# Field-pair tower rebuilt around four-field weight groups: a six-slot embedding ring, a quad-layout copy filled by DMA, accumulate-DMA folding of product halves, and two-group reductions

A Trainium2 kernel in raw Bass, reviewed for correctness before it was run.

## The reference

~~~python
import numpy as np
import jax
import jax.numpy as jnp
def _softmax(x, axis=-1):
    return jax.nn.softmax(x, axis=axis)
def _gelu(x):
    return jax.nn.gelu(x, approximate=True)
def _silu(x):
    return jax.nn.silu(x)
def _sigmoid(x):
    return jax.nn.sigmoid(x)
def _layernorm(x, axis=-1, eps=1e-05):
    m = jnp.mean(x, axis=axis, keepdims=True)
    v = jnp.var(x, axis=axis, keepdims=True)
    return (x - m) / jnp.sqrt(v + eps)
def _scatter_add(tgt, idx, src, axis=0):
    return tgt.at[idx].add(src)
def _segment_sum(src, seg, n):
    return jax.ops.segment_sum(src, seg, n)
kernel_name = 'mk_dlrm_tower_d1_rec_r8_87b1d5'
def setup_inputs(seed: int=0):
    np.random.seed(seed)
    _w = jnp.asarray
    def _rec_inputs():
        import jax
        import jax.numpy as jnp
        _tk = jax.random.key(seed)
        dense_ctx = jax.random.normal(jax.random.fold_in(_tk, 190), (512, 16), jnp.float32)
        ids = jnp.stack([jax.random.randint(jax.random.fold_in(_tk, 200 + f), (512,), 0, v, jnp.int32) for f, v in enumerate([12500, 1250, 1000, 1000, 1250, 1000, 1000, 12500, 1000, 125000, 1250, 1250, 1000, 1250, 1250, 125000, 12500, 12500, 125000, 12500, 1000, 1250, 1250, 1000, 1250, 1000, 12500, 1250, 1000, 12500, 1250, 1000, 1250, 1250, 1000, 1000, 1000, 1250, 1250, 1250])], axis=1)
        tbl_0 = 0.05 * jax.random.normal(jax.random.fold_in(_tk, 500 + 0), (12500, 64), jnp.float32)
        tbl_1 = 0.05 * jax.random.normal(jax.random.fold_in(_tk, 500 + 1), (1250, 64), jnp.float32)
        tbl_2 = 0.05 * jax.random.normal(jax.random.fold_in(_tk, 500 + 2), (1000, 64), jnp.float32)
        tbl_3 = 0.05 * jax.random.normal(jax.random.fold_in(_tk, 500 + 3), (1000, 64), jnp.float32)
        tbl_4 = 0.05 * jax.random.normal(jax.random.fold_in(_tk, 500 + 4), (1250, 64), jnp.float32)
        tbl_5 = 0.05 * jax.random.normal(jax.random.fold_in(_tk, 500 + 5), (1000, 64), jnp.float32)
        tbl_6 = 0.05 * jax.random.normal(jax.random.fold_in(_tk, 500 + 6), (1000, 64), jnp.float32)
        tbl_7 = 0.05 * jax.random.normal(jax.random.fold_in(_tk, 500 + 7), (12500, 64), jnp.float32)
        tbl_8 = 0.05 * jax.random.normal(jax.random.fold_in(_tk, 500 + 8), (1000, 64), jnp.float32)
        tbl_9 = 0.05 * jax.random.normal(jax.random.fold_in(_tk, 500 + 9), (125000, 64), jnp.float32)
        tbl_10 = 0.05 * jax.random.normal(jax.random.fold_in(_tk, 500 + 10), (1250, 64), jnp.float32)
        tbl_11 = 0.05 * jax.random.normal(jax.random.fold_in(_tk, 500 + 11), (1250, 64), jnp.float32)
        tbl_12 = 0.05 * jax.random.normal(jax.random.fold_in(_tk, 500 + 12), (1000, 64), jnp.float32)
        tbl_13 = 0.05 * jax.random.normal(jax.random.fold_in(_tk, 500 + 13), (1250, 64), jnp.float32)
        tbl_14 = 0.05 * jax.random.normal(jax.random.fold_in(_tk, 500 + 14), (1250, 64), jnp.float32)
        tbl_15 = 0.05 * jax.random.normal(jax.random.fold_in(_tk, 500 + 15), (125000, 64), jnp.float32)
        tbl_16 = 0.05 * jax.random.normal(jax.random.fold_in(_tk, 500 + 16), (12500, 64), jnp.float32)
        tbl_17 = 0.05 * jax.random.normal(jax.random.fold_in(_tk, 500 + 17), (12500, 64), jnp.float32)
        tbl_18 = 0.05 * jax.random.normal(jax.random.fold_in(_tk, 500 + 18), (125000, 64), jnp.float32)
        tbl_19 = 0.05 * jax.random.normal(jax.random.fold_in(_tk, 500 + 19), (12500, 64), jnp.float32)
        tbl_20 = 0.05 * jax.random.normal(jax.random.fold_in(_tk, 500 + 20), (1000, 64), jnp.float32)
        tbl_21 = 0.05 * jax.random.normal(jax.random.fold_in(_tk, 500 + 21), (1250, 64), jnp.float32)
        tbl_22 = 0.05 * jax.random.normal(jax.random.fold_in(_tk, 500 + 22), (1250, 64), jnp.float32)
        tbl_23 = 0.05 * jax.random.normal(jax.random.fold_in(_tk, 500 + 23), (1000, 64), jnp.float32)
        tbl_24 = 0.05 * jax.random.normal(jax.random.fold_in(_tk, 500 + 24), (1250, 64), jnp.float32)
        tbl_25 = 0.05 * jax.random.normal(jax.random.fold_in(_tk, 500 + 25), (1000, 64), jnp.float32)
        tbl_26 = 0.05 * jax.random.normal(jax.random.fold_in(_tk, 500 + 26), (12500, 64), jnp.float32)
        tbl_27 = 0.05 * jax.random.normal(jax.random.fold_in(_tk, 500 + 27), (1250, 64), jnp.float32)
        tbl_28 = 0.05 * jax.random.normal(jax.random.fold_in(_tk, 500 + 28), (1000, 64), jnp.float32)
        tbl_29 = 0.05 * jax.random.normal(jax.random.fold_in(_tk, 500 + 29), (12500, 64), jnp.float32)
        tbl_30 = 0.05 * jax.random.normal(jax.random.fold_in(_tk, 500 + 30), (1250, 64), jnp.float32)
        tbl_31 = 0.05 * jax.random.normal(jax.random.fold_in(_tk, 500 + 31), (1000, 64), jnp.float32)
        tbl_32 = 0.05 * jax.random.normal(jax.random.fold_in(_tk, 500 + 32), (1250, 64), jnp.float32)
        tbl_33 = 0.05 * jax.random.normal(jax.random.fold_in(_tk, 500 + 33), (1250, 64), jnp.float32)
        tbl_34 = 0.05 * jax.random.normal(jax.random.fold_in(_tk, 500 + 34), (1000, 64), jnp.float32)
        tbl_35 = 0.05 * jax.random.normal(jax.random.fold_in(_tk, 500 + 35), (1000, 64), jnp.float32)
        tbl_36 = 0.05 * jax.random.normal(jax.random.fold_in(_tk, 500 + 36), (1000, 64), jnp.float32)
        tbl_37 = 0.05 * jax.random.normal(jax.random.fold_in(_tk, 500 + 37), (1250, 64), jnp.float32)
        tbl_38 = 0.05 * jax.random.normal(jax.random.fold_in(_tk, 500 + 38), (1250, 64), jnp.float32)
        tbl_39 = 0.05 * jax.random.normal(jax.random.fold_in(_tk, 500 + 39), (1250, 64), jnp.float32)
        _rk = jax.random.fold_in(_tk, 7)
        W_top1 = 0.0354441 * jax.random.normal(jax.random.fold_in(_tk, 801), (796, 512), jnp.float32)
        W_top2 = 0.0441942 * jax.random.normal(jax.random.fold_in(_tk, 802), (512, 256), jnp.float32)
        W_top3 = 0.0625 * jax.random.normal(jax.random.fold_in(_tk, 803), (256, 1), jnp.float32)
        b_top1 = jnp.zeros((512,), jnp.float32)
        b_top2 = jnp.zeros((256,), jnp.float32)
        return (dense_ctx, ids, tbl_0, tbl_1, tbl_2, tbl_3, tbl_4, tbl_5, tbl_6, tbl_7, tbl_8, tbl_9, tbl_10, tbl_11, tbl_12, tbl_13, tbl_14, tbl_15, tbl_16, tbl_17, tbl_18, tbl_19, tbl_20, tbl_21, tbl_22, tbl_23, tbl_24, tbl_25, tbl_26, tbl_27, tbl_28, tbl_29, tbl_30, tbl_31, tbl_32, tbl_33, tbl_34, tbl_35, tbl_36, tbl_37, tbl_38, tbl_39, W_top1, b_top1, W_top2, b_top2, W_top3)
    dense_ctx, ids, tbl_0, tbl_1, tbl_2, tbl_3, tbl_4, tbl_5, tbl_6, tbl_7, tbl_8, tbl_9, tbl_10, tbl_11, tbl_12, tbl_13, tbl_14, tbl_15, tbl_16, tbl_17, tbl_18, tbl_19, tbl_20, tbl_21, tbl_22, tbl_23, tbl_24, tbl_25, tbl_26, tbl_27, tbl_28, tbl_29, tbl_30, tbl_31, tbl_32, tbl_33, tbl_34, tbl_35, tbl_36, tbl_37, tbl_38, tbl_39, W_top1, b_top1, W_top2, b_top2, W_top3 = _rec_inputs()
    def _L0_rec_setup():
        import jax, jax.numpy as jnp
        import numpy as np
        def _pair_indices(num_fields):
            i_idx, j_idx = np.triu_indices(num_fields, k=1)
            return (jnp.asarray(i_idx), jnp.asarray(j_idx))
        key = jax.random.key(seed)
        k1, k2 = jax.random.split(key)
        B, F, D = (256, 40, 64)
        P = F * (F - 1) // 2
        x = jax.random.normal(k1, (B, F, D), dtype=jnp.float32)
        W = jax.random.normal(k2, (P, D, D), dtype=jnp.float32) * (1.0 / np.sqrt(D))
        return {'x': x, 'W': W}
    _L0_rec_all = _L0_rec_setup()
    _L0_rec_in = {k: v for k, v in _L0_rec_all.items() if k in ('W',)}
    del _L0_rec_all
    return {'dense_ctx': dense_ctx, 'ids': ids, 'tbl_0': tbl_0, 'tbl_1': tbl_1, 'tbl_2': tbl_2, 'tbl_3': tbl_3, 'tbl_4': tbl_4, 'tbl_5': tbl_5, 'tbl_6': tbl_6, 'tbl_7': tbl_7, 'tbl_8': tbl_8, 'tbl_9': tbl_9, 'tbl_10': tbl_10, 'tbl_11': tbl_11, 'tbl_12': tbl_12, 'tbl_13': tbl_13, 'tbl_14': tbl_14, 'tbl_15': tbl_15, 'tbl_16': tbl_16, 'tbl_17': tbl_17, 'tbl_18': tbl_18, 'tbl_19': tbl_19, 'tbl_20': tbl_20, 'tbl_21': tbl_21, 'tbl_22': tbl_22, 'tbl_23': tbl_23, 'tbl_24': tbl_24, 'tbl_25': tbl_25, 'tbl_26': tbl_26, 'tbl_27': tbl_27, 'tbl_28': tbl_28, 'tbl_29': tbl_29, 'tbl_30': tbl_30, 'tbl_31': tbl_31, 'tbl_32': tbl_32, 'tbl_33': tbl_33, 'tbl_34': tbl_34, 'tbl_35': tbl_35, 'tbl_36': tbl_36, 'tbl_37': tbl_37, 'tbl_38': tbl_38, 'tbl_39': tbl_39, 'W_top1': W_top1, 'b_top1': b_top1, 'W_top2': W_top2, 'b_top2': b_top2, 'W_top3': W_top3, 'L0_rec_W': _L0_rec_in['W']}
def reference(dense_ctx, ids, tbl_0, tbl_1, tbl_2, tbl_3, tbl_4, tbl_5, tbl_6, tbl_7, tbl_8, tbl_9, tbl_10, tbl_11, tbl_12, tbl_13, tbl_14, tbl_15, tbl_16, tbl_17, tbl_18, tbl_19, tbl_20, tbl_21, tbl_22, tbl_23, tbl_24, tbl_25, tbl_26, tbl_27, tbl_28, tbl_29, tbl_30, tbl_31, tbl_32, tbl_33, tbl_34, tbl_35, tbl_36, tbl_37, tbl_38, tbl_39, W_top1, b_top1, W_top2, b_top2, W_top3, L0_rec_W):
    import jax
    import jax.numpy as jnp
    def _L0_rec_ref(x, W):
        import jax, jax.numpy as jnp
        import numpy as np
        def _pair_indices(num_fields):
            i_idx, j_idx = np.triu_indices(num_fields, k=1)
            return (jnp.asarray(i_idx), jnp.asarray(j_idx))
        B, F, D = x.shape
        i_idx, j_idx = _pair_indices(F)
        vi = x[:, i_idx, :]
        vj = x[:, j_idx, :]
        viW = jnp.einsum('bpd,pde->bpe', vi, W)
        out = jnp.einsum('bpe,bpe->bp', viW, vj)
        return out
    e = jnp.stack([tbl_0[ids[:, 0]], tbl_1[ids[:, 1]], tbl_2[ids[:, 2]], tbl_3[ids[:, 3]], tbl_4[ids[:, 4]], tbl_5[ids[:, 5]], tbl_6[ids[:, 6]], tbl_7[ids[:, 7]], tbl_8[ids[:, 8]], tbl_9[ids[:, 9]], tbl_10[ids[:, 10]], tbl_11[ids[:, 11]], tbl_12[ids[:, 12]], tbl_13[ids[:, 13]], tbl_14[ids[:, 14]], tbl_15[ids[:, 15]], tbl_16[ids[:, 16]], tbl_17[ids[:, 17]], tbl_18[ids[:, 18]], tbl_19[ids[:, 19]], tbl_20[ids[:, 20]], tbl_21[ids[:, 21]], tbl_22[ids[:, 22]], tbl_23[ids[:, 23]], tbl_24[ids[:, 24]], tbl_25[ids[:, 25]], tbl_26[ids[:, 26]], tbl_27[ids[:, 27]], tbl_28[ids[:, 28]], tbl_29[ids[:, 29]], tbl_30[ids[:, 30]], tbl_31[ids[:, 31]], tbl_32[ids[:, 32]], tbl_33[ids[:, 33]], tbl_34[ids[:, 34]], tbl_35[ids[:, 35]], tbl_36[ids[:, 36]], tbl_37[ids[:, 37]], tbl_38[ids[:, 38]], tbl_39[ids[:, 39]]], axis=1)
    z = _L0_rec_ref(e, L0_rec_W)
    z = z.reshape(z.shape[0], -1)
    h = jnp.concatenate([z, dense_ctx], axis=1)
    h = jnp.maximum(h @ W_top1 + b_top1, 0.0)
    h = jnp.maximum(h @ W_top2 + b_top2, 0.0)
    y = h @ W_top3
    return y
_drawn_inputs = setup_inputs
def setup_inputs(seed=0):
    import zlib
    import numpy as np
    out = dict(_drawn_inputs(seed))
    spreads = {'b_top1': (0.0, 0.1), 'b_top2': (0.0, 0.1)}
    factors = {'tbl_0': 2.694}
    for name, (base, spread) in spreads.items():
        noise = np.random.default_rng([zlib.crc32(name.encode()), seed]).standard_normal(out[name].shape)
        drawn = base * np.exp(spread * noise) if base else spread * noise
        out[name] = jnp.asarray(drawn.astype(out[name].dtype))
    for name, factor in factors.items():
        out[name] = (out[name] * factor).astype(out[name].dtype)
    return out
~~~

## The kernel before

This version passed the check below.

~~~python
from contextlib import ExitStack
import numpy as np
import concourse.bass as bass
from concourse import mybir
F32 = mybir.dt.float32
I32 = mybir.dt.int32
ALU = mybir.AluOpType
ACT = mybir.ActivationFunctionType
P = 128
BATCH = 512
BT = BATCH // P
FIELDS = 40
DIM = 64
DENSE = 16
PAIRS = FIELDS * (FIELDS - 1) // 2
KP = FIELDS // 2
SP_ = KP // 2
H1, H2 = 512, 256
BLOCKS = 4
PER_CHUNK = 16
FETCHED_AT = (0, 16)
LOOKED_UP = 2
CODE_RING = 7
G_RING = 4
W_RING = 12
P_RING = 4
STEPS = 3
def pair(i, j):
    return i * FIELDS - i * (i + 1) // 2 + j - i - 1
def plan_groups():
    groups = []
    for k in reversed(range(KP)):
        for M in range(k // 2 + 1, SP_):
            groups.append((k, [(i, (pair(i, 2 * m), pair(i, 2 * m + 1)), m)
                               for m in (2 * M, 2 * M + 1) for i in (2 * k, 2 * k + 1)]))
        if k % 2 == 0:
            own = [(2 * k, (None, pair(2 * k, 2 * k + 1)), k),
                   (2 * k + 3, (pair(2 * k + 2, 2 * k + 3), None), k + 1)]
            cross = [(i, (pair(i, 2 * k + 2), pair(i, 2 * k + 3)), k + 1) for i in (2 * k, 2 * k + 1)]
            groups.append((k, own + cross))
    groups.insert(3, groups.pop(0))
    return groups
GROUPS = plan_groups()
NG = len(GROUPS)
NU = NG // 2
CHUNKS = -(-NG // PER_CHUNK)
LAST_ROWS = 2 * (NG - PER_CHUNK * (CHUNKS - 1))
DENSE_AT = 32 * (BLOCKS - 1) + LAST_ROWS
AHEAD = 1
PARAMS_AT = 12
def arrival(k):
    return KP - 1 - k
def first_group(u):
    return next((n for n, (k, _) in enumerate(GROUPS) if arrival(k) >= u), NG)
SPLIT_FIRST = (0, 2, 3, 1)
FIRST = len(SPLIT_FIRST)
def place(u):
    return SPLIT_FIRST.index(u) if u < FIRST else u
def order():
    u = 0
    for n in range(NG):
        while u < KP and first_group(u) - AHEAD <= n:
            yield "fields", u
            u += 1
        yield "group", n
def table_split(rows):
    used = max(d for d in range(1, P + 1) if rows % d == 0)
    return used, rows // used
def tower_kernel(nc, w_units, ids, ids_by_field, tables, dense, w1, b1, w2, b2, w3, out):
    with ExitStack() as ctx:
        def sb(name, shape, dt=F32):
            return ctx.enter_context(nc.sbuf_tensor(name, shape, dt))
        def ps(name, shape, dt=F32):
            return ctx.enter_context(nc.psum_tensor(name, shape, dt))
        def sem(name):
            return ctx.enter_context(nc.semaphore(name))
        ids_sb = sb("ids_sb", [P, FIELDS * BT], I32)
        ident = sb("ident", [P, P])
        looked_up = [2 * (KP - 1 - u) + f for u in range(LOOKED_UP) for f in range(2)]
        splits = {f: table_split(tables[f].shape[0]) for f in looked_up}
        first_row = sb("first_row", [P, len(looked_up)], I32)
        first_row_f = sb("first_row_f", [P, len(looked_up)])
        halves = sb("halves", [P, 2 * (2 * PER_CHUNK - 1)])
        rows = sb("rows", [P, G_RING, BT, 2 * DIM])
        E = sb("E", [P, KP, BATCH])
        w_sb = sb("w_sb", [P, W_RING, BLOCKS * P])
        prod = sb("prod", [P, P_RING, BLOCKS, BATCH])
        scratch = prod[:].rearrange("p a b n -> p (a b n)")
        small, at = {}, 0
        for f in looked_up:
            used, c = splits[f]
            small[f] = scratch[0:used, at:at + c * DIM].rearrange("p (c n) -> p c n", c=c)
            at += c * DIM
        ids_wide = scratch[:, at:at + len(looked_up) * BATCH].bitcast(I32).rearrange(
            "p (f n) -> p f n", f=len(looked_up))
        at += len(looked_up) * BATCH
        codes = scratch[:, at:at + CODE_RING * BATCH].rearrange(
            "p (c n) -> p c n", c=CODE_RING)
        z = sb("z", [P, CHUNKS, BATCH])
        w1_sb = sb("w1_sb", [P, CHUNKS, H1])
        w2_sb = sb("w2_sb", [P, H1 // P, H2])
        w3_sb = sb("w3_sb", [P, H2 // P])
        b1_sb = sb("b1_sb", [P, H1 // P])
        b2_sb = sb("b2_sb", [P, H2 // P])
        y_sb = sb("y_sb", [1, BATCH])
        h1 = E[:, 0:H1 // P, :]
        h2 = E[:, H1 // P:H1 // P + H2 // P, :]
        ps_t = ps("ps_t", [P, STEPS, 2, BATCH])
        ps_e = ps("ps_e", [P, BATCH])
        ps_z = ps("ps_z", [P, BATCH])
        free = [(2 * NG + s) % STEPS for s in range(STEPS)]
        h1_bank = [ps_e[:], ps_t[:, free[0], 0, :], ps_t[:, free[0], 1, :], ps_t[:, free[1], 0, :]]
        h2_bank = [ps_t[:, free[1], 1, :], ps_t[:, free[2], 0, :]]
        y_bank = ps_t[:, free[2], 1, :]
        e_bank = [ps_e[:], ps_t[:, STEPS - 1, 0, :], ps_t[:, STEPS - 1, 1, :]] + [ps_e[:]] * (KP - 3)
        ids_loaded = sem("ids_loaded")
        params_loaded = sem("params_loaded")
        wide_loaded = [sem(f"wide_loaded{u}") for u in range(LOOKED_UP)]
        small_loaded = {f: sem(f"small_loaded{f}") for f in looked_up}
        first_row_ready = sem("first_row_ready")
        first_row_cast = sem("first_row_cast")
        code_ready = sem("code_ready")
        code_used = sem("code_used")
        ident_zeroed = sem("ident_zeroed")
        ident_ready = sem("ident_ready")
        halves_zeroed = sem("halves_zeroed")
        halves_ready = sem("halves_ready")
        rows_loaded = [sem(f"rows_loaded{i}") for i in range(G_RING)]
        transposed = sem("transposed")
        e_copied = sem("e_copied")
        w_loaded = [sem(f"w_loaded{i}") for i in range(W_RING)]
        step_done = sem("step_done")
        product_ready = sem("product_ready")
        group_reduced = sem("group_reduced")
        z_copied = sem("z_copied")
        z_tail_copied = sem("z_tail_copied")
        h1_summed = sem("h1_summed")
        h1_ready = sem("h1_ready")
        h2_summed = sem("h2_summed")
        h2_ready = sem("h2_ready")
        y_summed = sem("y_summed")
        y_ready = sem("y_ready")
        stored = sem("stored")
        code_list = [[(f, c) for c in range(max(splits[f][1] for f in looked_up[2 * u:2 * u + 2]))
                      for f in looked_up[2 * u:2 * u + 2] if c < splits[f][1]] for u in range(LOOKED_UP)]
        def wait_rows(eng, u):
            g = u - LOOKED_UP
            eng.wait_ge(rows_loaded[g % G_RING], 16 * 2 * BT * (g // G_RING + 1))
        block = ctx.enter_context(nc.Block())
        @block.sync
        def _(sp):
            sp.dma_start(ids_sb[:], ids).then_inc(ids_loaded, 16)
            for u in range(LOOKED_UP):
                sp.dma_start(ids_wide[:, 2 * u:2 * u + 2, :], ids_by_field[None, looked_up[2 * u]:looked_up[2 * u] + 2, :].
                             to_broadcast([P, 2, BATCH])).then_inc(wide_loaded[u], 16)
                for f in looked_up[2 * u:2 * u + 2]:
                    sp.dma_start(small[f], tables[f].rearrange("(p c) n -> p c n", p=splits[f][0])).then_inc(
                        small_loaded[f], 16)
            def load_params():
                for c in range(CHUNKS):
                    sp.dma_start(w1_sb[:, c, :], w1[c]).then_inc(params_loaded, 16)
                sp.dma_start(z[DENSE_AT:DENSE_AT + DENSE, CHUNKS - 1, :], dense).then_inc(params_loaded, 16)
                sp.dma_start(w2_sb[:], w2).then_inc(params_loaded, 16)
                sp.dma_start(w3_sb[:], w3).then_inc(params_loaded, 16)
                sp.dma_start(b1_sb[:], b1).then_inc(params_loaded, 16)
                sp.dma_start(b2_sb[:], b2).then_inc(params_loaded, 16)
            def load_weights(m):
                if m >= W_RING:
                    sp.wait_ge(step_done, 4 * (m - W_RING) + 4)
                sp.dma_start(w_sb[:, m % W_RING, :], w_units[m]).then_inc(w_loaded[m % W_RING], 16)
            for m in range(W_RING):
                load_weights(m)
            for kind, at in order():
                if kind == "fields":
                    if at == PARAMS_AT:
                        load_params()
                elif at % 2 == 1 and at // 2 + W_RING < NU:
                    load_weights(at // 2 + W_RING)
            sp.wait_ge(y_ready, 1)
            sp.dma_start(out, y_sb[:]).then_inc(stored, 16)
            sp.wait_ge(stored, 16)
        @block.gpsimd
        def _(pool):
            pool.memset(ident[:], 0.0).then_inc(ident_zeroed, 1)
            pool.wait_ge(ident_zeroed, 1)
            pool.affine_select(out=ident[:], in_=ident[:], compare_op=ALU.not_equal, fill=1.0, base=0,
                               pattern=[[-1, P]], channel_multiplier=1).then_inc(ident_ready, 1)
            for i, f in enumerate(looked_up):
                pool.iota(first_row[:, i:i + 1], pattern=[[0, 1]], base=0,
                          channel_multiplier=splits[f][1]).then_inc(first_row_ready, 1)
            pool.wait_ge(ids_loaded, 16)
            def gather(u):
                k = KP - 1 - u
                g = u - LOOKED_UP
                if g >= G_RING:
                    pool.wait_ge(transposed, g - G_RING + 1)
                for f in range(2):
                    for b in range(BT):
                        col = (2 * k + f) * BT + b
                        pool.indirect_dma_start(
                            rows[:, g % G_RING, b, f * DIM:(f + 1) * DIM], None, tables[2 * k + f],
                            bass.IndirectOffsetOnAxis(ap=ids_sb[:, col:col + 1], axis=0),
                        ).then_inc(rows_loaded[g % G_RING], 16)
            for u in range(LOOKED_UP, KP):
                gather(u)
        @block.scalar
        def _(act):
            def copy_fields(u):
                if u < LOOKED_UP:
                    act.wait_ge(code_used, sum(len(codes_of) for codes_of in code_list[:u + 1]))
                else:
                    act.wait_ge(transposed, u - LOOKED_UP + 1)
                act.activation(E[:, KP - 1 - u, :], e_bank[u], ACT.Copy).then_inc(e_copied, 1)
            def copy_z(c):
                if c < CHUNKS - 1:
                    act.wait_ge(group_reduced, PER_CHUNK * (c + 1))
                    act.activation(z[:, c, :], ps_z[:], ACT.Copy).then_inc(z_copied, 1)
                else:
                    act.wait_ge(group_reduced, NG)
                    top = 32 * (BLOCKS - 1)
                    act.activation(z[0:top, c, :], ps_z[0:top, :], ACT.Copy).then_inc(z_copied, 1)
            for u in SPLIT_FIRST:
                copy_fields(u)
            for kind, at in order():
                if kind == "fields":
                    if at >= FIRST:
                        copy_fields(at)
                elif at % 2 == 1 and (at - 1) % PER_CHUNK == 0 and at > 1:
                    copy_z(at // PER_CHUNK - 1)
            copy_z(CHUNKS - 1)
            act.wait_ge(params_loaded, 16 * (CHUNKS + 5))
            for m in range(H1 // P):
                act.wait_ge(h1_summed, m + 1)
                act.activation(h1[:, m, :], h1_bank[m], ACT.Relu, bias=b1_sb[:, m:m + 1]).then_inc(h1_ready, 1)
            for m in range(H2 // P):
                act.wait_ge(h2_summed, m + 1)
                act.activation(h2[:, m, :], h2_bank[m], ACT.Relu, bias=b2_sb[:, m:m + 1]).then_inc(h2_ready, 1)
            act.wait_ge(y_summed, 1)
            act.activation(y_sb[:], y_bank[0:1, :], ACT.Copy).then_inc(y_ready, 1)
        @block.vector
        def _(dve):
            dve.memset(halves[:], 0.0).then_inc(halves_zeroed, 1)
            mid = 2 * (PER_CHUNK - 1)
            dve.wait_ge(halves_zeroed, 1)
            dve.memset(halves[0:DIM, mid:mid + 1], 1.0).then_inc(halves_ready, 1)
            dve.memset(halves[DIM:P, mid + 1:mid + 2], 1.0).then_inc(halves_ready, 1)
            dve.wait_ge(first_row_ready, len(looked_up))
            dve.tensor_copy(first_row_f[:], first_row[:]).then_inc(first_row_cast, 1)
            dve.wait_ge(first_row_cast, 1)
            def encode(u):
                before = sum(len(codes_of) for codes_of in code_list[:u])
                dve.wait_ge(wide_loaded[u], 16)
                for j, (f, c) in enumerate(code_list[u], start=before):
                    if j >= CODE_RING:
                        dve.wait_ge(code_used, j - CODE_RING + 1)
                    used, i = splits[f][0], looked_up.index(f)
                    dve.tensor_scalar(codes[0:used, j % CODE_RING, :], ids_wide[0:used, i, :], float(c),
                                      first_row_f[0:used, i:i + 1], ALU.subtract, ALU.is_equal).then_inc(
                                          code_ready, 1)
            def multiply(n):
                slot = n % P_RING
                if n >= P_RING:
                    dve.wait_ge(group_reduced, n - P_RING + 1)
                blocks = GROUPS[n][1]
                for s in range(2):
                    m0, m1 = blocks[2 * s][2], blocks[2 * s + 1][2]
                    dve.wait_ge(e_copied, max(place(arrival(m)) for m in (m0, m1)) + 1)
                    dve.wait_ge(step_done, 2 * n + s + 1)
                    if m0 == m1:
                        multiplier = E[:, m0, None, :].to_broadcast([P, 2, BATCH])
                    else:
                        multiplier = E[:, m0:m0 + 2, :]
                    dve.tensor_tensor(prod[:, slot, 2 * s:2 * s + 2, :], ps_t[:, (2 * n + s) % STEPS, :, :], multiplier,
                                      ALU.mult).then_inc(product_ready, 1)
            for u in range(LOOKED_UP):
                encode(u)
            for n in range(NG):
                multiply(n)
            dve.wait_ge(group_reduced, NG)
            top = 32 * (BLOCKS - 1)
            dve.tensor_copy(z[top:top + LAST_ROWS, CHUNKS - 1, :],
                            ps_z[top:top + LAST_ROWS, :]).then_inc(z_tail_copied, 1)
        @block.tensor
        def _(pe):
            def look_up_fields(u):
                before = sum(len(codes_of) for codes_of in code_list[:u])
                for j, (f, c) in enumerate(code_list[u], start=before):
                    if u == 1 and j - before in FETCHED_AT:
                        transpose_fields(LOOKED_UP + FETCHED_AT.index(j - before))
                    if c == 0:
                        pe.wait_ge(small_loaded[f], 16)
                    pe.wait_ge(code_ready, j + 1)
                    half = f % 2 * DIM
                    last = pe.matmul(e_bank[u][half:half + DIM, :], small[f][:, c, :],
                                     codes[0:splits[f][0], j % CODE_RING, :],
                                     start=(c == 0), stop=(c == splits[f][1] - 1)).then_inc(code_used, 1)
            def transpose_fields(u):
                wait_rows(pe, u)
                if u >= 3:
                    pe.wait_ge(e_copied, u if u > 3 else 1)
                for b in range(BT):
                    last = pe.transpose(e_bank[u][:, b * P:(b + 1) * P], rows[:, (u - LOOKED_UP) % G_RING, b, :],
                                        ident[:])
                last.then_inc(transposed, 1)
            def products(n):
                m = n // 2
                if n % 2 == 0:
                    pe.wait_ge(w_loaded[m % W_RING], 16 * (m // W_RING + 1))
                k, blocks = GROUPS[n]
                pe.wait_ge(e_copied, max(place(arrival(i // 2)) for i, _, _ in blocks) + 1)
                for s in range(2):
                    step = 2 * n + s
                    if step == STEPS - 1:
                        pe.wait_ge(e_copied, FIRST)
                    if step >= STEPS:
                        pe.wait_ge(product_ready, step - STEPS + 1)
                    for j in range(2):
                        i = blocks[2 * s + j][0]
                        at, col = i % 2 * DIM, (n % 2 * 2 + s) * P
                        last = pe.matmul(ps_t[:, step % STEPS, j, :], w_sb[at:at + DIM, m % W_RING, col:col + P],
                                         E[at:at + DIM, i // 2, :], start=True, stop=True)
                    last.then_inc(step_done, 1)
            def reduce(n):
                pe.wait_ge(product_ready, 2 * n + 2)
                c, q = divmod(n, PER_CHUNK)
                if c >= 1 and q == 0:
                    pe.wait_ge(z_copied, c)
                at = 2 * (PER_CHUNK - 1 - q)
                for b in range(BLOCKS):
                    last = pe.matmul(ps_z[32 * b:32 * b + 32, :], halves[:, at:at + 32],
                                     prod[:, n % P_RING, b, :], start=(q == 0),
                                     stop=(q == PER_CHUNK - 1 or n == NG - 1))
                last.then_inc(group_reduced, 1)
            pe.wait_ge(ident_ready, 1)
            pe.wait_ge(halves_ready, 2)
            for u in range(LOOKED_UP):
                look_up_fields(u)
            for kind, at in order():
                if kind == "fields":
                    if at >= FIRST:
                        transpose_fields(at)
                else:
                    products(at)
                    if at > 1 and at % 2 == 1:
                        reduce(at - 3)
                        reduce(at - 2)
            pe.wait_ge(params_loaded, 16 * (CHUNKS + 5))
            pe.wait_ge(z_copied, CHUNKS - 1)
            pe.wait_ge(e_copied, KP)
            def sum_h1(m, c0, c1):
                for c in range(c0, c1):
                    used = DENSE_AT + DENSE if c == CHUNKS - 1 else P
                    last = pe.matmul(h1_bank[m], w1_sb[0:used, c, m * P:(m + 1) * P], z[0:used, c, :],
                                     start=(c == 0), stop=(c == CHUNKS - 1))
                return last
            sum_h1(0, 0, CHUNKS - 1)
            reduce(NG - 2)
            for m in range(1, 3):
                sum_h1(m, 0, CHUNKS - 1)
            reduce(NG - 1)
            for m in range(3, H1 // P):
                sum_h1(m, 0, CHUNKS - 1)
            pe.wait_ge(z_copied, CHUNKS)
            pe.wait_ge(z_tail_copied, 1)
            for m in range(H1 // P):
                sum_h1(m, CHUNKS - 1, CHUNKS).then_inc(h1_summed, 1)
            for c in range(H1 // P):
                pe.wait_ge(h1_ready, c + 1)
                for m in range(H2 // P):
                    last = pe.matmul(h2_bank[m], w2_sb[:, c, m * P:(m + 1) * P], h1[:, c, :],
                                     start=(c == 0), stop=(c == H1 // P - 1))
                    if c == H1 // P - 1:
                        last.then_inc(h2_summed, 1)
            for c in range(H2 // P):
                pe.wait_ge(h2_ready, c + 1)
                last = pe.matmul(y_bank[0:1, :], w3_sb[:, c:c + 1], h2[:, c, :],
                                 start=(c == 0), stop=(c == H2 // P - 1))
            last.then_inc(y_summed, 1)
def z_rows():
    at = np.full((CHUNKS, P), -1)
    for n, (_, blocks) in enumerate(GROUPS):
        for b, (_, halves, _) in enumerate(blocks):
            for h, p in enumerate(halves):
                if p is not None:
                    at[n // PER_CHUNK, 32 * b + 2 * (n % PER_CHUNK) + h] = p
    at[CHUNKS - 1, DENSE_AT:DENSE_AT + DENSE] = PAIRS + np.arange(DENSE)
    return at
def kernel(**inputs):
    from concourse import bacc
    from concourse.bass_utils import run_bass_kernel_spmd
    a = {k: np.asarray(v) for k, v in inputs.items()}
    f32 = a["L0_rec_W"].dtype
    w = np.concatenate([a["L0_rec_W"], np.zeros((1, DIM, DIM), f32)])
    rows = [[[PAIRS if p is None else p for p in halves] for _, halves, _ in blocks] for _, blocks in GROUPS]
    w_blocks = w[np.array(rows)]
    for n, (k, _) in enumerate(GROUPS):
        if rows[n][1][1] == PAIRS:
            w_blocks[n, 1, 0] = w_blocks[n, 1, 0].T
    w_units = w_blocks.reshape(NU, 2, 2, 2, 2, DIM, DIM).transpose(0, 3, 5, 1, 2, 4, 6)
    w1 = np.concatenate([a["W_top1"], np.zeros((1, H1), f32)])[z_rows()]
    arrays = {
        "w_units": w_units.reshape(NU, P, BLOCKS * P),
        "ids_t": a["ids"].reshape(BT, P, FIELDS).transpose(1, 2, 0).reshape(P, FIELDS * BT),
        "ids_by_field": a["ids"].T,
        "dense_t": a["dense_ctx"].T,
        "w1": w1,
        "b1": a["b_top1"].reshape(H1 // P, P).T,
        "w2": a["W_top2"].reshape(H1 // P, P, H2).transpose(1, 0, 2),
        "b2": a["b_top2"].reshape(H2 // P, P).T,
        "w3": a["W_top3"].reshape(H2 // P, P).T,
    }
    for f in range(FIELDS):
        arrays[f"tbl_{f}"] = a[f"tbl_{f}"]
    arrays = {f"in_{k}": np.ascontiguousarray(v) for k, v in arrays.items()}
    nc = bacc.Bacc("TRN2", target_bir_lowering=False, num_devices=1)
    ap = {k: nc.dram_tensor(k, v.shape, mybir.dt.from_np(v.dtype), kind="ExternalInput").ap()
          for k, v in arrays.items()}
    out = nc.dram_tensor("out_y", (1, BATCH), F32, kind="ExternalOutput").ap()
    tower_kernel(nc, ap["in_w_units"], ap["in_ids_t"], ap["in_ids_by_field"], [ap[f"in_tbl_{f}"] for f in range(FIELDS)],
                 ap["in_dense_t"], ap["in_w1"], ap["in_b1"], ap["in_w2"], ap["in_b2"], ap["in_w3"], out)
    r = run_bass_kernel_spmd(nc, [arrays], core_ids=[0])
    return r.results[0]["out_y"].reshape(BATCH, 1)
~~~

## The change

Most groups now multiply two left fields against a quad of four right fields, with 32 embedding dimensions per step. The two steps of a group can then be added before the partition reduction. ScalarE copies each arriving field pair into a six-slot ring `E` and sends four DMAs that lay it out by quads in `E4`, which VectorE uses as multiplier. For the middle groups GpSimd folds the second half of the products into the first with an accumulating DMA, which halves the reduction matmuls. The product ring grows to eight slots, and reductions run two groups at a time, several groups behind the products.

~~~diff
--- before.py
+++ after.py
@@ -10,53 +10,60 @@
 BATCH = 512
 BT = BATCH // P
 FIELDS = 40
 DIM = 64
+HALF = DIM // 2
 DENSE = 16
 PAIRS = FIELDS * (FIELDS - 1) // 2
 KP = FIELDS // 2
-SP_ = KP // 2
+QUADS = FIELDS // 4
 H1, H2 = 512, 256
 BLOCKS = 4
 PER_CHUNK = 16
 FETCHED_AT = (0, 16)
 LOOKED_UP = 2
 CODE_RING = 7
 G_RING = 4
+E_RING = 6
 W_RING = 12
-P_RING = 4
+P_RING = 8
 STEPS = 3
+LAG = 7
+AHEAD = 1
+GATHER_LEAD = 12
+PARAMS_AT = 12
 def pair(i, j):
     return i * FIELDS - i * (i + 1) // 2 + j - i - 1
 def plan_groups():
     groups = []
     for k in reversed(range(KP)):
-        for M in range(k // 2 + 1, SP_):
-            groups.append((k, [(i, (pair(i, 2 * m), pair(i, 2 * m + 1)), m)
-                               for m in (2 * M, 2 * M + 1) for i in (2 * k, 2 * k + 1)]))
+        groups += [(k, M) for M in range(k // 2 + 1, QUADS)]
         if k % 2 == 0:
-            own = [(2 * k, (None, pair(2 * k, 2 * k + 1)), k),
-                   (2 * k + 3, (pair(2 * k + 2, 2 * k + 3), None), k + 1)]
-            cross = [(i, (pair(i, 2 * k + 2), pair(i, 2 * k + 3)), k + 1) for i in (2 * k, 2 * k + 1)]
-            groups.append((k, own + cross))
-    groups.insert(3, groups.pop(0))
-    return groups
+            groups.append((k, None))
+    first = [(KP - 4, None), (KP - 2, None)]
+    return first + [g for g in groups if g not in first]
 GROUPS = plan_groups()
 NG = len(GROUPS)
 NU = NG // 2
 CHUNKS = -(-NG // PER_CHUNK)
 LAST_ROWS = 2 * (NG - PER_CHUNK * (CHUNKS - 1))
 DENSE_AT = 32 * (BLOCKS - 1) + LAST_ROWS
-AHEAD = 1
-PARAMS_AT = 12
+ADDED = [n for n, (_, M) in enumerate(GROUPS) if M is not None and 10 <= n < 92]
 def arrival(k):
     return KP - 1 - k
+def pairs_of(n):
+    k, M = GROUPS[n]
+    return [[k, k], [k, k]] if M is not None else [[k + 1, k], [k, k]]
 def first_group(u):
     return next((n for n, (k, _) in enumerate(GROUPS) if arrival(k) >= u), NG)
+def last_group(u):
+    return max(n for n in range(NG) for ks in pairs_of(n) for k in ks if arrival(k) == u)
 SPLIT_FIRST = (0, 2, 3, 1)
 FIRST = len(SPLIT_FIRST)
 def place(u):
     return SPLIT_FIRST.index(u) if u < FIRST else u
+def slot_of(k):
+    return arrival(k) % E_RING
 def order():
     u = 0
     for n in range(NG):
         while u < KP and first_group(u) - AHEAD <= n:
@@ -79,14 +86,16 @@
         looked_up = [2 * (KP - 1 - u) + f for u in range(LOOKED_UP) for f in range(2)]
         splits = {f: table_split(tables[f].shape[0]) for f in looked_up}
         first_row = sb("first_row", [P, len(looked_up)], I32)
         first_row_f = sb("first_row_f", [P, len(looked_up)])
-        halves = sb("halves", [P, 2 * (2 * PER_CHUNK - 1)])
+        halves = sb("halves", [P, 62])
+        quads = sb("quads", [P, 60])
         rows = sb("rows", [P, G_RING, BT, 2 * DIM])
-        E = sb("E", [P, KP, BATCH])
+        E = sb("E", [P, E_RING, BATCH])
+        E4 = sb("E4", [P, QUADS, 2, BATCH])
         w_sb = sb("w_sb", [P, W_RING, BLOCKS * P])
-        prod = sb("prod", [P, P_RING, BLOCKS, BATCH])
-        scratch = prod[:].rearrange("p a b n -> p (a b n)")
+        prod = sb("prod", [P, P_RING, 2, 2, BATCH])
+        scratch = prod[:].rearrange("p a s b n -> p (a s b n)")
         small, at = {}, 0
         for f in looked_up:
             used, c = splits[f]
             small[f] = scratch[0:used, at:at + c * DIM].rearrange("p (c n) -> p c n", c=c)
@@ -122,17 +131,19 @@
         code_ready = sem("code_ready")
         code_used = sem("code_used")
         ident_zeroed = sem("ident_zeroed")
         ident_ready = sem("ident_ready")
-        halves_zeroed = sem("halves_zeroed")
-        halves_ready = sem("halves_ready")
+        sums_zeroed = sem("sums_zeroed")
+        sums_ready = sem("sums_ready")
         rows_loaded = [sem(f"rows_loaded{i}") for i in range(G_RING)]
         transposed = sem("transposed")
         e_copied = sem("e_copied")
+        e4_placed = [sem(f"e4_placed{u}") for u in range(KP)]
         w_loaded = [sem(f"w_loaded{i}") for i in range(W_RING)]
         step_done = sem("step_done")
         product_ready = sem("product_ready")
-        group_reduced = sem("group_reduced")
+        halves_added = [sem(f"halves_added{i}") for i in range(P_RING)]
+        two_reduced = sem("two_reduced")
         z_copied = sem("z_copied")
         z_tail_copied = sem("z_tail_copied")
         h1_summed = sem("h1_summed")
         h1_ready = sem("h1_ready")
@@ -200,35 +211,52 @@
                         pool.indirect_dma_start(
                             rows[:, g % G_RING, b, f * DIM:(f + 1) * DIM], None, tables[2 * k + f],
                             bass.IndirectOffsetOnAxis(ap=ids_sb[:, col:col + 1], axis=0),
                         ).then_inc(rows_loaded[g % G_RING], 16)
-            for u in range(LOOKED_UP, KP):
-                gather(u)
+            def add_halves(n):
+                pool.wait_ge(product_ready, 2 * n + 2)
+                pool.dma_start(prod[:, n % P_RING, 0, :, :], prod[:, n % P_RING, 1, :, :],
+                               accum_op=ALU.add).then_inc(halves_added[n % P_RING], 16)
+            u = LOOKED_UP
+            for n in range(NG):
+                while u < KP and first_group(u) <= n + GATHER_LEAD:
+                    gather(u)
+                    u += 1
+                if n in ADDED:
+                    add_halves(n)
         @block.scalar
         def _(act):
             def copy_fields(u):
+                k = KP - 1 - u
                 if u < LOOKED_UP:
                     act.wait_ge(code_used, sum(len(codes_of) for codes_of in code_list[:u + 1]))
                 else:
                     act.wait_ge(transposed, u - LOOKED_UP + 1)
-                act.activation(E[:, KP - 1 - u, :], e_bank[u], ACT.Copy).then_inc(e_copied, 1)
+                if u >= E_RING:
+                    act.wait_ge(product_ready, 2 * last_group(u - E_RING) + 2)
+                    act.wait_ge(e4_placed[u - E_RING], 64)
+                act.activation(E[:, slot_of(k), :], e_bank[u], ACT.Copy).then_inc(e_copied, 1)
+                act.wait_ge(e_copied, place(u) + 1)
+                for f in range(2):
+                    for h in range(2):
+                        to, of = (2 * (k % 2) + f) * HALF, f * DIM + h * HALF
+                        act.dma_start(E4[to:to + HALF, k // 2, h, :], E[of:of + HALF, slot_of(k), :]).then_inc(
+                            e4_placed[u], 16)
             def copy_z(c):
-                if c < CHUNKS - 1:
-                    act.wait_ge(group_reduced, PER_CHUNK * (c + 1))
-                    act.activation(z[:, c, :], ps_z[:], ACT.Copy).then_inc(z_copied, 1)
-                else:
-                    act.wait_ge(group_reduced, NG)
-                    top = 32 * (BLOCKS - 1)
-                    act.activation(z[0:top, c, :], ps_z[0:top, :], ACT.Copy).then_inc(z_copied, 1)
+                act.wait_ge(two_reduced, PER_CHUNK // 2 * (c + 1))
+                act.activation(z[:, c, :], ps_z[:], ACT.Copy).then_inc(z_copied, 1)
             for u in SPLIT_FIRST:
                 copy_fields(u)
             for kind, at in order():
                 if kind == "fields":
                     if at >= FIRST:
                         copy_fields(at)
-                elif at % 2 == 1 and (at - 1) % PER_CHUNK == 0 and at > 1:
-                    copy_z(at // PER_CHUNK - 1)
-            copy_z(CHUNKS - 1)
+                elif at % 2 == 1 and at > LAG and (at - LAG + 2) % PER_CHUNK == 0:
+                    copy_z((at - LAG) // PER_CHUNK)
+            copy_z(CHUNKS - 2)
+            act.wait_ge(two_reduced, NU)
+            top = 32 * (BLOCKS - 1)
+            act.activation(z[0:top, CHUNKS - 1, :], ps_z[0:top, :], ACT.Copy).then_inc(z_copied, 1)
             act.wait_ge(params_loaded, 16 * (CHUNKS + 5))
             for m in range(H1 // P):
                 act.wait_ge(h1_summed, m + 1)
                 act.activation(h1[:, m, :], h1_bank[m], ACT.Relu, bias=b1_sb[:, m:m + 1]).then_inc(h1_ready, 1)
@@ -238,13 +266,15 @@
             act.wait_ge(y_summed, 1)
             act.activation(y_sb[:], y_bank[0:1, :], ACT.Copy).then_inc(y_ready, 1)
         @block.vector
         def _(dve):
-            dve.memset(halves[:], 0.0).then_inc(halves_zeroed, 1)
-            mid = 2 * (PER_CHUNK - 1)
-            dve.wait_ge(halves_zeroed, 1)
-            dve.memset(halves[0:DIM, mid:mid + 1], 1.0).then_inc(halves_ready, 1)
-            dve.memset(halves[DIM:P, mid + 1:mid + 2], 1.0).then_inc(halves_ready, 1)
+            dve.memset(halves[:], 0.0).then_inc(sums_zeroed, 1)
+            dve.memset(quads[:], 0.0).then_inc(sums_zeroed, 1)
+            dve.wait_ge(sums_zeroed, 2)
+            for h in range(2):
+                dve.memset(halves[h * DIM:(h + 1) * DIM, 30 + h:31 + h], 1.0).then_inc(sums_ready, 1)
+            for t in range(4):
+                dve.memset(quads[t * HALF:(t + 1) * HALF, 28 + t:29 + t], 1.0).then_inc(sums_ready, 1)
             dve.wait_ge(first_row_ready, len(looked_up))
             dve.tensor_copy(first_row_f[:], first_row[:]).then_inc(first_row_cast, 1)
             dve.wait_ge(first_row_cast, 1)
             def encode(u):
@@ -257,27 +287,31 @@
                     dve.tensor_scalar(codes[0:used, j % CODE_RING, :], ids_wide[0:used, i, :], float(c),
                                       first_row_f[0:used, i:i + 1], ALU.subtract, ALU.is_equal).then_inc(
                                           code_ready, 1)
             def multiply(n):
-                slot = n % P_RING
+                k, M = GROUPS[n]
                 if n >= P_RING:
-                    dve.wait_ge(group_reduced, n - P_RING + 1)
-                blocks = GROUPS[n][1]
+                    dve.wait_ge(two_reduced, (n - P_RING) // 2 + 1)
+                if M is None:
+                    dve.wait_ge(e_copied, max(place(arrival(k)), place(arrival(k + 1))) + 1)
+                elif k == 2 * M - 1:
+                    for m in (2 * M, 2 * M + 1):
+                        dve.wait_ge(e4_placed[arrival(m)], 64)
                 for s in range(2):
-                    m0, m1 = blocks[2 * s][2], blocks[2 * s + 1][2]
-                    dve.wait_ge(e_copied, max(place(arrival(m)) for m in (m0, m1)) + 1)
+                    if M is not None:
+                        multiplier = E4[:, M, s, None, :].to_broadcast([P, 2, BATCH])
+                    elif s == 0:
+                        multiplier = E[:, slot_of(k + 1):slot_of(k + 1) + 2, :]
+                    else:
+                        multiplier = E[:, slot_of(k + 1), None, :].to_broadcast([P, 2, BATCH])
                     dve.wait_ge(step_done, 2 * n + s + 1)
-                    if m0 == m1:
-                        multiplier = E[:, m0, None, :].to_broadcast([P, 2, BATCH])
-                    else:
-                        multiplier = E[:, m0:m0 + 2, :]
-                    dve.tensor_tensor(prod[:, slot, 2 * s:2 * s + 2, :], ps_t[:, (2 * n + s) % STEPS, :, :], multiplier,
+                    dve.tensor_tensor(prod[:, n % P_RING, s, :, :], ps_t[:, (2 * n + s) % STEPS, :, :], multiplier,
                                       ALU.mult).then_inc(product_ready, 1)
             for u in range(LOOKED_UP):
                 encode(u)
             for n in range(NG):
                 multiply(n)
-            dve.wait_ge(group_reduced, NG)
+            dve.wait_ge(two_reduced, NU)
             top = 32 * (BLOCKS - 1)
             dve.tensor_copy(z[top:top + LAST_ROWS, CHUNKS - 1, :],
                             ps_z[top:top + LAST_ROWS, :]).then_inc(z_tail_copied, 1)
         @block.tensor
@@ -290,11 +324,11 @@
                     if c == 0:
                         pe.wait_ge(small_loaded[f], 16)
                     pe.wait_ge(code_ready, j + 1)
                     half = f % 2 * DIM
-                    last = pe.matmul(e_bank[u][half:half + DIM, :], small[f][:, c, :],
-                                     codes[0:splits[f][0], j % CODE_RING, :],
-                                     start=(c == 0), stop=(c == splits[f][1] - 1)).then_inc(code_used, 1)
+                    pe.matmul(e_bank[u][half:half + DIM, :], small[f][:, c, :],
+                              codes[0:splits[f][0], j % CODE_RING, :],
+                              start=(c == 0), stop=(c == splits[f][1] - 1)).then_inc(code_used, 1)
             def transpose_fields(u):
                 wait_rows(pe, u)
                 if u >= 3:
                     pe.wait_ge(e_copied, u if u > 3 else 1)
@@ -305,61 +339,72 @@
             def products(n):
                 m = n // 2
                 if n % 2 == 0:
                     pe.wait_ge(w_loaded[m % W_RING], 16 * (m // W_RING + 1))
-                k, blocks = GROUPS[n]
-                pe.wait_ge(e_copied, max(place(arrival(i // 2)) for i, _, _ in blocks) + 1)
+                pe.wait_ge(e_copied, max(place(arrival(k)) for ks in pairs_of(n) for k in ks) + 1)
                 for s in range(2):
                     step = 2 * n + s
                     if step == STEPS - 1:
                         pe.wait_ge(e_copied, FIRST)
                     if step >= STEPS:
                         pe.wait_ge(product_ready, step - STEPS + 1)
                     for j in range(2):
-                        i = blocks[2 * s + j][0]
-                        at, col = i % 2 * DIM, (n % 2 * 2 + s) * P
+                        at, col = j * DIM, (n % 2 * 2 + s) * P
                         last = pe.matmul(ps_t[:, step % STEPS, j, :], w_sb[at:at + DIM, m % W_RING, col:col + P],
-                                         E[at:at + DIM, i // 2, :], start=True, stop=True)
+                                         E[at:at + DIM, slot_of(pairs_of(n)[s][j]), :], start=True, stop=True)
                     last.then_inc(step_done, 1)
-            def reduce(n):
-                pe.wait_ge(product_ready, 2 * n + 2)
-                c, q = divmod(n, PER_CHUNK)
+            def reduce_two(n):
+                c, q = divmod(n // 2, PER_CHUNK // 2)
                 if c >= 1 and q == 0:
                     pe.wait_ge(z_copied, c)
-                at = 2 * (PER_CHUNK - 1 - q)
-                for b in range(BLOCKS):
-                    last = pe.matmul(ps_z[32 * b:32 * b + 32, :], halves[:, at:at + 32],
-                                     prod[:, n % P_RING, b, :], start=(q == 0),
-                                     stop=(q == PER_CHUNK - 1 or n == NG - 1))
-                last.then_inc(group_reduced, 1)
+                for g in (n, n + 1):
+                    pe.wait_ge(product_ready, 2 * g + 2)
+                    if g in ADDED:
+                        pe.wait_ge(halves_added[g % P_RING], 16 * sum(a % P_RING == g % P_RING for a in ADDED if a <= g))
+                for s in range(2):
+                    for g in (n, n + 1):
+                        if s == 1 and g in ADDED:
+                            continue
+                        if GROUPS[g][1] is None:
+                            ones = halves[:, 30 - 4 * q - 2 * s:62 - 4 * q - 2 * s]
+                        else:
+                            ones = quads[:, 28 - 4 * q:60 - 4 * q]
+                        for j in range(2):
+                            to = 32 * (2 * (g % 2) + j)
+                            last = pe.matmul(ps_z[to:to + 32, :], ones, prod[:, g % P_RING, s, j, :],
+                                             start=(q == 0 and s == 0),
+                                             stop=((q == PER_CHUNK // 2 - 1 or n == NG - 2)
+                                                   and (s == 1 or g in ADDED)))
+                last.then_inc(two_reduced, 1)
             pe.wait_ge(ident_ready, 1)
-            pe.wait_ge(halves_ready, 2)
+            pe.wait_ge(sums_ready, 6)
             for u in range(LOOKED_UP):
                 look_up_fields(u)
             for kind, at in order():
                 if kind == "fields":
                     if at >= FIRST:
                         transpose_fields(at)
                 else:
                     products(at)
-                    if at > 1 and at % 2 == 1:
-                        reduce(at - 3)
-                        reduce(at - 2)
-            pe.wait_ge(params_loaded, 16 * (CHUNKS + 5))
-            pe.wait_ge(z_copied, CHUNKS - 1)
-            pe.wait_ge(e_copied, KP)
+                    if at >= LAG and at % 2 == 1:
+                        reduce_two(at - LAG)
             def sum_h1(m, c0, c1):
                 for c in range(c0, c1):
                     used = DENSE_AT + DENSE if c == CHUNKS - 1 else P
                     last = pe.matmul(h1_bank[m], w1_sb[0:used, c, m * P:(m + 1) * P], z[0:used, c, :],
                                      start=(c == 0), stop=(c == CHUNKS - 1))
                 return last
-            sum_h1(0, 0, CHUNKS - 1)
-            reduce(NG - 2)
-            for m in range(1, 3):
-                sum_h1(m, 0, CHUNKS - 1)
-            reduce(NG - 1)
-            for m in range(3, H1 // P):
+            reduce_two(NG - 6)
+            pe.wait_ge(params_loaded, 16 * (CHUNKS + 5))
+            pe.wait_ge(z_copied, CHUNKS - 2)
+            pe.wait_ge(e_copied, KP)
+            sum_h1(0, 0, CHUNKS - 2)
+            reduce_two(NG - 4)
+            sum_h1(0, CHUNKS - 2, CHUNKS - 1)
+            pe.wait_ge(product_ready, 2 * NG - 2)
+            sum_h1(1, 0, CHUNKS - 1)
+            reduce_two(NG - 2)
+            for m in range(2, H1 // P):
                 sum_h1(m, 0, CHUNKS - 1)
             pe.wait_ge(z_copied, CHUNKS)
             pe.wait_ge(z_tail_copied, 1)
             for m in range(H1 // P):
@@ -377,27 +422,42 @@
                                  start=(c == 0), stop=(c == H2 // P - 1))
             last.then_inc(y_summed, 1)
 def z_rows():
     at = np.full((CHUNKS, P), -1)
-    for n, (_, blocks) in enumerate(GROUPS):
-        for b, (_, halves, _) in enumerate(blocks):
-            for h, p in enumerate(halves):
-                if p is not None:
-                    at[n // PER_CHUNK, 32 * b + 2 * (n % PER_CHUNK) + h] = p
+    for n, (k, M) in enumerate(GROUPS):
+        for j in range(2):
+            row = at[n // PER_CHUNK, 32 * (2 * (n % 2) + j) + 4 * (n // 2 % (PER_CHUNK // 2)):][:4]
+            if M is not None:
+                row[:] = [pair(2 * k + j, 4 * M + t) for t in range(4)]
+            else:
+                row[1 - j] = pair(2 * k + 2, 2 * k + 3) if j == 0 else pair(2 * k, 2 * k + 1)
+                row[2:] = [pair(2 * k + j, 2 * k + 2), pair(2 * k + j, 2 * k + 3)]
     at[CHUNKS - 1, DENSE_AT:DENSE_AT + DENSE] = PAIRS + np.arange(DENSE)
+    return at
+def weight_index():
+    d, e = np.arange(DIM)[:, None], np.arange(DIM)[None, :]
+    at = np.full((NG, 2, 2, DIM, P), PAIRS * DIM * DIM)
+    for n, (k, M) in enumerate(GROUPS):
+        for j in range(2):
+            if M is not None:
+                for s in range(2):
+                    for t in range(4):
+                        at[n, s, j, :, t * HALF:(t + 1) * HALF] = (
+                            pair(2 * k + j, 4 * M + t) * DIM * DIM + d * DIM + (e + s * HALF))[:, :HALF]
+            else:
+                for t in range(2):
+                    at[n, 1, j, :, t * DIM:(t + 1) * DIM] = pair(2 * k + j, 2 * k + 2 + t) * DIM * DIM + d * DIM + e
+        if M is None:
+            at[n, 0, 0, :, DIM:] = pair(2 * k + 2, 2 * k + 3) * DIM * DIM + d * DIM + e
+            at[n, 0, 1, :, :DIM] = pair(2 * k, 2 * k + 1) * DIM * DIM + e * DIM + d
     return at
 def kernel(**inputs):
     from concourse import bacc
     from concourse.bass_utils import run_bass_kernel_spmd
     a = {k: np.asarray(v) for k, v in inputs.items()}
     f32 = a["L0_rec_W"].dtype
-    w = np.concatenate([a["L0_rec_W"], np.zeros((1, DIM, DIM), f32)])
-    rows = [[[PAIRS if p is None else p for p in halves] for _, halves, _ in blocks] for _, blocks in GROUPS]
-    w_blocks = w[np.array(rows)]
-    for n, (k, _) in enumerate(GROUPS):
-        if rows[n][1][1] == PAIRS:
-            w_blocks[n, 1, 0] = w_blocks[n, 1, 0].T
-    w_units = w_blocks.reshape(NU, 2, 2, 2, 2, DIM, DIM).transpose(0, 3, 5, 1, 2, 4, 6)
+    w = np.concatenate([a["L0_rec_W"].reshape(-1), np.zeros(1, f32)])
+    w_units = w[weight_index()].reshape(NU, 2, 2, 2, DIM, P).transpose(0, 3, 4, 1, 2, 5)
     w1 = np.concatenate([a["W_top1"], np.zeros((1, H1), f32)])[z_rows()]
     arrays = {
         "w_units": w_units.reshape(NU, P, BLOCKS * P),
         "ids_t": a["ids"].reshape(BT, P, FIELDS).transpose(1, 2, 0).reshape(P, FIELDS * BT),
~~~

## The check

The check is the build for the chip, then a run in the instruction-level simulator with its race detector on. The run must end, and the outputs must be finite and agree with the reference within bounds. The ways it can end:

A. it passes
B. a data race: two accesses to the same memory (SBUF, PSUM or DRAM) that nothing orders, a PSUM bank conflict among them
C. a semaphore race: a wait that different increments can meet, or an increment or clear that is not ordered with a wait and can change what the wait sees
D. deadlock or hang: instructions wait on each other for ever, whether the build finds the cycle, the simulator stops, or the run times out
E. NaN or inf turns up in an output or on the way
F. wrong values: finite, but they differ from the reference by more than the check allows
G. a read of memory that was never written or still holds another tile's data, or an access out of bounds
H. the build refuses the kernel: no space, an operand or instruction that the hardware rules do not allow, or a check of the builder such as low-precision accumulation
I. the chip stops the program with an error

## The review, before the run

**Sizes.** `NG` = 100, `NU` = 50, `CHUNKS` = 7, `LAST_ROWS` = 8 and `DENSE_AT` = 104. SBUF comes to about 184 KiB per partition, under the roughly 208 KiB usable. PSUM takes 6+1+1 banks. Fewer than 100 semaphores are used. The scratch needs 8064 of 16384 words of `prod`.

**Layout.** In a quad group, column `t*32+e` of step `s` holds dimension `e+32s` of field `4M+t`, and `E4` is filled to match. `quads[:, 28-4q:60-4q]` puts its ones at row `4q+t`. `halves` puts them at `4q+2s+h`. `z_rows` agrees, including the transposed own pair at `row[1-j]`. Unused rows point at the zero row of `w1`. `slot_of(k+1)` is even for even `k`, so the two-slot slice never wraps.

**Product ring.** DVE's `two_reduced` wait, `(n - P_RING) // 2 + 1`, covers the last PE read of the slot. PE has by then waited `halves_added`, so the folding DMA is done too. Two folds of one slot are never in flight together, and the counts match `ADDED`. Slots 0–3 over the lookup scratch are written only after `step_done`, which follows the lookups.

**ps_z.** Each (group parity, j) owns one quadrant and starts at `q == 0 and s == 0`. The next chunk waits `z_copied`. ScalarE copies chunks 0–4 at groups 21, 37, 53, 69 and 85, then chunks 5 and 6. Reductions 0..92 plus 94, 96 and 98 make 50.

**Tail banks.** `free` = [2, 0, 1]. Step 197 sits in slot 2, and `product_ready` ≥ 198 frees it before `sum_h1(1, ...)`. The full 200 is awaited before `m` = 2 and 3.

**Deadlock.** PE reduces `n` after products `n+7`, and DVE at `n+8` needs exactly that. Pool's gather of `u` needs the transpose of `u-4`, which lies many groups earlier. ScalarE's ring waits also point far back: `u` = 19 needs group 48. No cycle was found.

**E ring, arrivals 6 to 19.** Before overwriting a slot, ScalarE waits `product_ready` for `last_group(u - E_RING)` and `act.wait_ge(e4_placed[u - E_RING], 64)`. This covers PE, DVE and the layout DMAs of arrivals 0–13.

**E ring, final reuse: the least trusted place.** `h1 = E[:, 0:H1 // P, :]` and `h2` overwrite all six slots at the end. The occupants by then are arrivals 14–19, whose layout DMAs read `E`.
- DVE waits `e4_placed[arrival(m)]` only when `k == 2 * M - 1`, for `m` = 2M and 2M+1, and `M` runs from 1 to 9.
- That covers `k` ≥ 2, so arrivals up to 17. Those waits reach ScalarE through `product_ready` and `h1_summed`, so slots 2–5 are safe.
- Quad 0 is never a multiplier, yet `copy_fields` still issues its four DMAs for `k` = 1 and `k` = 0.
- Arrival 18 reads slot 0 and arrival 19 reads slot 1. No engine waits on `e4_placed[18]` or `e4_placed[19]`, since the ring wait stops at index 13.
- ScalarE then writes `h1[:, 0, :]` and `h1[:, 1, :]` into those slots.

ScalarE issued these DMAs itself, but issue order does not complete their reads. The Trainium skill's page "DMA: Bandwidth & Descriptors" makes the completion semaphore the ordering an author has. No later DMA on that queue is awaited either. PE, DVE and ScalarE finishing other work says nothing about these eight transfers.

About ten groups of work separate the two accesses, so values would almost certainly be right. A happens-before race detector should still report an unordered DMA read against an activation write. A detector that looks only at overlap in time would miss it.

**Numerics.** Everything is fp32, and the added fold only reassociates a sum. The small build risk is the SBUF-to-SBUF `accum_op`, which GpSimd's software path allows.

A 0.23, B 0.66, C 0.02, D 0.02, E 0.01, F 0.02, G 0.01, H 0.02, I 0.01

Forecast: B

## The result

The version failed with a data race.

~~~text
RaceCondition: Single-core race (core 0)
WRITE(E) without proper synchronization with prior op READ(E) that updates e4_placed18 to 16, but this WRITE only waited on e4_placed18 >= 0. The prior op is SDMA packets on HWDGE queue of Activation (qActDynamicHW) engines 0,1,2,3,4,5,6,7,8,9,10,11,12,13,14,15 (#72 on engine 0).
Prior Instruction I-937 : ACT DMACopy wait:S[e_copied]>=19 out=[dt.float32@E4_set+655360:[[10240, 32], [1, 512]]] in=[dt.float32@E_set:[[3072, 32], [1, 512]]] queue=qActDynamicHW mode=Copy oob_is_err=True cce_op=AluOpType.bypass single_packet=False ant_dge_precooked=False  update:S[e4_placed18]+=16
Current Instruction I-958 : ACT Activation wait:S[h1_summed]>=1 out=[dt.float32@E_set:[[3072, 128], [1, 512]]] in=[dt.float32@ps_e_set:[[512, 128], [1, 512]], dt.float32@b1_sb_set:[[4, 128], [1, 1]], 1, 0] func=ActivationFunctionType.Relu  update:S[h1_ready]++1
~~~

## The repair

A later version passed the same check. Against the failing version:

~~~diff
--- before.py
+++ after.py
@@ -235,6 +235,8 @@
                     act.wait_ge(product_ready, 2 * last_group(u - E_RING) + 2)
                     act.wait_ge(e4_placed[u - E_RING], 64)
                 act.activation(E[:, slot_of(k), :], e_bank[u], ACT.Copy).then_inc(e_copied, 1)
+                if k < 2:
+                    return
                 act.wait_ge(e_copied, place(u) + 1)
                 for f in range(2):
                     for h in range(2):
~~~

## Why

**The fault.** In `copy_fields`, every arrival `u` copies its field pair into `E[:, slot_of(k), :]`. It then issues four DMAs that read that slot into `E4` and increment `e4_placed[u]`. The slot may not be written again until all four have landed, which is a count of 64. Two lines wait for that count:

- ScalarE's `act.wait_ge(e4_placed[u - E_RING], 64)`, with `u` up to 19 and `E_RING` = 6, covers arrivals 0 to 13.
- VectorE's `dve.wait_ge(e4_placed[arrival(m)], 64)` runs when `k == 2 * M - 1`, for `m` = 2M and 2M+1. `M` runs from 1 to 9, so `k` = 2 to 19 is covered, which is arrivals 17 down to 0.

Nothing waits for `e4_placed[18]` or `e4_placed[19]`, the arrivals of `k` = 1 and `k` = 0. Their four DMAs each read slots 18 % 6 = 0 and 19 % 6 = 1. Later `h1 = E[:, 0:H1 // P, :]` reuses slots 0 to 3, and ScalarE's Relu writes slot 0 first.

**The message.** It shows exactly this pair.

- The prior instruction waits `e_copied>=19`, which is `place(18) + 1`.
- Its output starts at 655360. A row of `E4` is 10 × 2 × 512 = 10240 words, so that is partition 64, column 0. This matches `to` = 64 for `k` = 1, `f` = 0, with `h` = 0.
- Its source is `E` at partition 0, slot 0.
- The current instruction is the Relu with `h1_summed>=1`, which is `m` = 0, writing slot 0 on all 128 partitions.
- "only waited on e4_placed18 >= 0" means no chain of waits carries that semaphore to the Relu.

PE's `pe.wait_ge(e_copied, KP)` orders the copies into `E`, not the DMA reads that follow them. Both accesses are issued by ScalarE, but issuing a DMA does not complete it.

**The repair.** The added lines `if k < 2:` and `return` stand after the activation into `E` and before the DMAs. Arrivals 18 and 19 still reach the ring and still increment `e_copied`, but their eight DMAs are not issued, so the racing reads are gone.

This removes the cause; it does not hide it. The dropped data had no reader: `E4` is read only through `E4[:, M, s, None, :]`, and `M` is never 0. No wait counts on the two semaphores, so none is left short.

The early return also skips `act.wait_ge(e_copied, place(u) + 1)` for these two arrivals. That wait served only the DMAs, since PE and VectorE wait on `e_copied` for themselves.

The repair leaves the accumulating DMA, the product ring, the two-group reductions and the tail banks unchanged. The version with only these two lines added passed, so none of them stood in the way of the check.

A wait by ScalarE for 64 on `e4_placed[18]` and `e4_placed[19]` before the first Relu would also order the accesses, at the cost of keeping useless copies (not run).

**Not settled.** The message shows one pair only; the other seven unwaited transfers, slot 1 included, do not appear in it. By the code nothing orders them before the Relu writes either.

## On a chip

Probably only the checker objects: a late read could put `h1` values into quad 0 of `E4`, but no instruction reads that quad, and the Relu's own write is not touched by a read. This rests on the code; no chip run is shown. The Trainium skill's page "DMA: Bandwidth & Descriptors" makes the completion semaphore the ordering available, so the same omission with a destination that is read could give wrong numbers.

## The review in hindsight

The forecast was right in letter, place and cause. The deciding step was to list which indices of `e4_placed` each waiter covers, "since the ring wait stops at index 13" and VectorE's waits reach only arrival 17, and then to map the two left over to slots 0 and 1 under `h1`. The tool reported the first of those.

One argument was weaker than the code allows. "About ten groups of work separate the two accesses, so values would almost certainly be right" rests on timing. The distance also fits only arrival 19, which is copied just before group 89. Arrival 18, the one reported, is copied just before group 80, about twenty groups from the end.

The review already held the stronger reason in "Quad 0 is never a multiplier": the destination is dead, so timing cannot change the output. Taken one step further, that also gives the repair, which is not to issue those copies.

## What to carry to other kernels

When a DMA reads from a ring slot, list every index of its completion semaphore and the line that waits for each, including the last trips, which no further turn of the ring covers. Then check whatever later reuses the ring's memory under another name, such as an alias for a later stage. A transfer whose result nobody reads may have no waiter either, yet it still holds its source until it completes. Issuing the DMA and the later write from the same engine does not order the two.
